# A change to a kernel

A Trainium2 kernel in raw Bass. Each change is traced through the code before it is run; then its result is given, and at the end why.

## The inputs

From the reference program:

~~~python
kernel_name = 'mk_conv_preact_d1_conv_nchw256_r4_664ca6'
_drawn_inputs = setup_inputs
def setup_inputs(seed: int=0):
    np.random.seed(seed)
    _w = jnp.asarray
    def _rec_inputs():
        import jax
        import jax.numpy as jnp
        _gk = jax.random.key(seed)
        x = -0.0003929 + 0.9999 * jax.random.normal(jax.random.fold_in(_gk, 1), (16, 64, 16, 16), jnp.float32)
        return x
    x = _rec_inputs()
    def _L0_conv_setup():
        import jax, jax.numpy as jnp
        import numpy as np
        HEADS = 8
        DIM_HEAD = 16
        DIM = 64
        HIDDEN = HEADS * DIM_HEAD
        EPS = 1e-05
        def group_norm(x, w, b, groups, eps=EPS):
            B, C, H, W = x.shape
            xg = x.reshape(B, groups, C // groups, H, W)
            mu = xg.mean(axis=(2, 3, 4), keepdims=True)
            var = xg.var(axis=(2, 3, 4), keepdims=True)
            xg = (xg - mu) * jax.lax.rsqrt(var + eps)
            x = xg.reshape(B, C, H, W)
            return x * w[None, :, None, None] + b[None, :, None, None]
        key = jax.random.key(seed)
        ks = jax.random.split(key, 4)
        B, H, W = (16, 16, 16)
        x = jax.random.normal(ks[0], (B, DIM, H, W), dtype=jnp.float32)
        qkv_w = jax.random.normal(ks[1], (3 * HIDDEN, DIM), dtype=jnp.float32) * 0.02
        qkv_b = jnp.zeros((3 * HIDDEN,), dtype=jnp.float32)
        out_w = jax.random.normal(ks[2], (DIM, HIDDEN), dtype=jnp.float32) * 0.02
        out_b = jnp.zeros((DIM,), dtype=jnp.float32)
        gn1_w = jnp.ones((DIM,), dtype=jnp.float32)
        gn1_b = jnp.zeros((DIM,), dtype=jnp.float32)
        gn2_w = jnp.ones((DIM,), dtype=jnp.float32)
        gn2_b = jnp.zeros((DIM,), dtype=jnp.float32)
        return {'x': x, 'gn1_w': gn1_w, 'gn1_b': gn1_b, 'qkv_w': qkv_w, 'qkv_b': qkv_b, 'out_w': out_w, 'out_b': out_b, 'gn2_w': gn2_w, 'gn2_b': gn2_b}
    _L0_conv_all = _L0_conv_setup()
    _L0_conv_in = {k: v for k, v in _L0_conv_all.items() if k in ('gn1_w', 'gn1_b', 'qkv_w', 'qkv_b', 'out_w', 'out_b', 'gn2_w', 'gn2_b')}
    del _L0_conv_all
    return {'x': x, 'L0_conv_gn1_w': _L0_conv_in['gn1_w'], 'L0_conv_gn1_b': _L0_conv_in['gn1_b'], 'L0_conv_qkv_w': _L0_conv_in['qkv_w'], 'L0_conv_qkv_b': _L0_conv_in['qkv_b'], 'L0_conv_out_w': _L0_conv_in['out_w'], 'L0_conv_out_b': _L0_conv_in['out_b'], 'L0_conv_gn2_w': _L0_conv_in['gn2_w'], 'L0_conv_gn2_b': _L0_conv_in['gn2_b']}
def setup_inputs(seed=0):
    import zlib
    import numpy as np
    out = dict(_drawn_inputs(seed))
    spreads = {'L0_conv_gn1_w': (1.0, 0.6),
     'L0_conv_gn1_b': (0.0, 0.507),
     'L0_conv_qkv_b': (0.0, 0.1),
     'L0_conv_out_b': (0.0, 0.1),
     'L0_conv_gn2_w': (1.0, 0.2),
     'L0_conv_gn2_b': (0.0, 0.1)}
    factors = {'L0_conv_qkv_w': 3.233}
    for name, (base, spread) in spreads.items():
        noise = np.random.default_rng([zlib.crc32(name.encode()), seed]).standard_normal(out[name].shape)
        drawn = base * np.exp(spread * noise) if base else spread * noise
        out[name] = jnp.asarray(drawn.astype(out[name].dtype))
    for name, factor in factors.items():
        out[name] = (out[name] * factor).astype(out[name].dtype)
    return out
~~~

## The kernel

This version passes the check below.

~~~python
import numpy as np
import concourse.bass as bass
import concourse.mybir as mybir
from contextlib import ExitStack
F32 = mybir.dt.float32
F32R = mybir.dt.float32r
ALU = mybir.AluOpType
ACT = mybir.ActivationFunctionType
AX = mybir.AxisListType
IMAGES, CHANNELS, SIDE = 16, 64, 16
PIX = SIDE * SIDE
HEADS, DIM = 8, 16
HIDDEN = HEADS * DIM
PAIRS = IMAGES // 2
P = 2 * CHANNELS
CHUNKS = PIX // 128
BLOCKS = 2 * CHUNKS
GROUPS = 32
GROUP_CH = CHANNELS // GROUPS
EPS = 1e-5
QSCALE = DIM ** -0.5
GROUPED = ((0, 2), (2, 5), (5, 8))
DIRECT = 2
DMA = 16
GN1_W, GN1_B, OUT_B, GN2_W, GN2_B, PARAMS = range(6)
CENTER, AVG_IMAGE, HEAD_MASK, MATRICES = range(4)
def attention_kernel(nc, x, params, weights, b_qkv, matrices, out):
    ctx = ExitStack()
    with ctx:
        def sb(name, shape, dt=F32):
            return ctx.enter_context(nc.sbuf_tensor(name, shape, dt))
        def sem(name):
            return ctx.enter_context(nc.semaphore(name))
        x_sb = sb("x_sb", [P, PAIRS, PIX])
        par_avg = sb("par_avg", [P, PARAMS + P])
        par, avg_group = par_avg[:, 0:PARAMS], par_avg[:, PARAMS:PARAMS + P]
        mats = sb("mats", [P, MATRICES, P])
        w_all = sb("w_all", [P, 3 * HIDDEN + CHANNELS])
        w_f, wo_sb = w_all[:, 0:3 * HIDDEN], w_all[:, 3 * HIDDEN:]
        w_hi = sb("w_hi", [P, 3 * HIDDEN], F32R)
        w_lo = sb("w_lo", [P, 3 * HIDDEN], F32R)
        brow = sb("brow", [P, 3 * HIDDEN])
        bsplit = sb("bsplit", [P, 3 * HIDDEN], F32R)
        ones = sb("ones", [P, 512], F32R)
        xstat = sb("xstat", [P, PAIRS, 6])
        xmv = sb("xmv", [P, PAIRS, 2])
        dev = sb("dev", [P, PAIRS])
        dev2 = sb("dev2", [P, PAIRS])
        gvar = sb("gvar", [P, PAIRS])
        pow_in = sb("pow_in", [P, PAIRS, 2])
        rstd = sb("rstd", [P, PAIRS, 2])
        minus_half = sb("minus_half", [P, 2 * PAIRS])
        coef_a = sb("coef_a", [P, PAIRS])
        mean_a = sb("mean_a", [P, PAIRS])
        coef_b = sb("coef_b", [P, PAIRS])
        coef_p = sb("coef_p", [P, PAIRS])
        mean_r = sb("mean_r", [P, PAIRS])
        rest0 = sb("rest0", [P, PAIRS])
        xn = sb("xn", [P, 2, PIX])
        split = sb("split", [P, 2, 2, PIX], F32R)
        xt = sb("xt", [P, 2, 2, PIX], F32R)
        kmx = sb("kmx", [128, BLOCKS * HEADS])
        ek = sb("ek", [128, 2, BLOCKS * HIDDEN])
        tree = sb("tree", [128, BLOCKS * HEADS, 8])
        tree2 = sb("tree2", [128, BLOCKS * HEADS, 4])
        tree3 = sb("tree3", [128, BLOCKS * HEADS, 2])
        ks = sb("ks", [128, 2, BLOCKS * HEADS])
        rks = sb("rks", [128, BLOCKS * HEADS])
        vs = sb("vs", [128, 2, BLOCKS * HIDDEN])
        nqmax = sb("nqmax", [HIDDEN, 2, 2])
        eq = sb("eq", [HIDDEN, 2, 2, PIX])
        qs = sb("qs", [HIDDEN, 2, 2])
        rq = sb("rq", [HIDDEN, 2, 2])
        ctxm = sb("ctxm", [HIDDEN, 2, HIDDEN])
        fold = sb("fold", [HIDDEN, 2, 2, CHANNELS])
        ostat = sb("ostat", [P, 6])
        omv = sb("omv", [P, 2, 2])
        cdev = sb("cdev", [P, 2])
        msq = sb("msq", [P, 2])
        ve = sb("ve", [P, 2])
        orstd = sb("orstd", [P, 2])
        obc = sb("obc", [P, 1])
        tm = sb("tm", [P, 2])
        coef_q = sb("coef_q", [P, 2])
        coef_r = sb("coef_r", [P, 2])
        tt = sb("tt", [P, 2, PIX])
        res = sb("res", [P, 2, PIX])
        def bank(name, shape):
            return ctx.enter_context(nc.psum_tensor(name, shape, F32))
        kv_ps = [bank(f"kv_ps{u}", [128, BLOCKS, 2, HEADS, DIM]) for u in range(2)]
        q_ps = bank("q_ps", [128, 2, PIX])
        c_ps = bank("c_ps", [128, 512])
        o_ps = [bank(f"o_ps{u}", [128, 512]) for u in range(2)]
        MEAN, VAR = PIX, PIX + 1
        ctx_ps = c_ps[:, 0:2 * HIDDEN]
        fold_ps = c_ps[:, 2 * HIDDEN:2 * HIDDEN + 2 * CHANNELS]
        gavg_banks = (o_ps[0], o_ps[1], o_ps[1])
        x_in = [sem(f"x_in{n}") for n in range(len(GROUPED))]
        par_in, mats_in, w_in, b_in = (sem(n) for n in ("par_in", "mats_in", "w_in", "b_in"))
        b_zero = sem("b_zero")
        ones_ready = sem("ones_ready")
        w_step = sem("w_step")
        w_ready = sem("w_ready")
        b_step = sem("b_step")
        b_ready = sem("b_ready")
        obc_done, obc_ready = sem("obc_done"), sem("obc_ready")
        xstat_ready, xmv_ready, gavg_done = sem("xstat_ready"), sem("xmv_ready"), sem("gavg_done")
        gn_step, pow_ready, rstd_ready = sem("gn_step"), sem("pow_ready"), sem("rstd_ready")
        coef_ready = sem("coef_ready")
        xn_ready, hi_ready, lo_ready = sem("xn_ready"), sem("hi_ready"), sem("lo_ready")
        xt_in = [sem(f"xt_in{u}") for u in range(2)]
        image1_done, kv_done, q_done = sem("image1_done"), sem("kv_done"), sem("q_done")
        kmax_ready, ksub_ready, kexp_ready = sem("kmax_ready"), sem("ksub_ready"), sem("kexp_ready")
        tree_step = sem("tree_step")
        ksum_ready, rks_ready, vs_ready = sem("ksum_ready"), sem("rks_ready"), sem("vs_ready")
        qmax_ready, qexp_ready, rq_ready = sem("qmax_ready"), sem("qexp_ready"), sem("rq_ready")
        ctx_done, ctxm_ready, fold_done, fold_ready = (
            sem("ctx_done"), sem("ctxm_ready"), sem("fold_done"), sem("fold_ready"))
        out_done, ostat_ready, omv_ready = sem("out_done"), sem("ostat_ready"), sem("omv_ready")
        cen_done, cdev_ready, msq_ready = sem("cen_done"), sem("cdev_ready"), sem("msq_ready")
        var_done, ve_ready, gn2_step, gn2_ready = (
            sem("var_done"), sem("ve_ready"), sem("gn2_step"), sem("gn2_ready"))
        tm_ready = sem("tm_ready")
        tt_ready, res_ready = sem("tt_ready"), sem("res_ready")
        stored = [sem(f"stored{u}") for u in range(2)]
        def at(j, u, lag):
            return 2 * j + u + lag, (u + lag) % 2, j + (u + lag) // 2
        def rows(image):
            return slice(image * CHANNELS, (image + 1) * CHANNELS)
        def there(p):
            return not isinstance(p, int) or 0 <= p < PAIRS
        def stacked(p):
            return not isinstance(p, int) or DIRECT <= p < PAIRS
        def wait(eng, semaphore, value):
            if not isinstance(value, int) or value > 0:
                eng.wait_ge(semaphore, value)
        def run_pipeline(eng, step, first, steady, last):
            a, b = steady if LOOPS else (last + 1, last + 1)
            for i in range(first, a):
                step(i // 2, i % 2)
            if b > a:
                with eng.Fori(a // 2, b // 2) as j:
                    for i in (a, a + 1):
                        step(j + (i // 2 - a // 2), i % 2)
            for i in range(b, last + 1):
                step(i // 2, i % 2)
        def group_of(p):
            return next(g for g, (a, b) in enumerate(GROUPED) if p < b) if isinstance(p, int) else len(GROUPED) - 1
        def of(tensor, p):
            return tensor[:, bass.ds(p, 1)]
        block = ctx.enter_context(nc.Block())
        @block.sync
        def _(sp):
            x_pair = x.rearrange("(p b) c n -> p (b c) n", b=2)
            o_pair = out.rearrange("(p b) c n -> p (b c) n", b=2)
            for n, (a, b) in enumerate(GROUPED):
                sp.dma_start(x_sb[:, a:b, :], x_pair[a:b].rearrange("p c n -> c p n")).then_inc(x_in[n], DMA)
            def stack(j, u):
                p, r, h = at(j, u, 2)
                if not stacked(p):
                    return
                wait(sp, hi_ready, p - 1)
                wait(sp, q_done, p - 1)
                for part in range(2):
                    if part:
                        wait(sp, lo_ready, p - 1)
                    for image in range(2):
                        sp.dma_start(xt[rows(part), r, image, :].bitcast(F32),
                                     split[rows(image), r, part, :].bitcast(F32)).then_inc(xt_in[r], DMA)
            def store(j, u):
                p, r, h = at(j, u, -3)
                if not there(p):
                    return
                wait(sp, res_ready, p + 1)
                sp.dma_start(o_pair[p], res[:, r, :]).then_inc(stored[r], DMA)
            def step(j, u):
                stack(j, u)
                store(j, u)
            run_pipeline(sp, step, 0, (4, 6), PAIRS + 2)
            for u in range(2):
                sp.wait_ge(stored[u], DMA * PAIRS // 2)
        @block.gpsimd
        def _(pool):
            nc.gpsimd.memset(brow[:], 0.0).then_inc(b_zero, 1)
            nc.gpsimd.memset(minus_half[:], -0.5)
            nc.gpsimd.memset(ones[:].bitcast(F32), 1.0).then_inc(ones_ready, 1)
            def group_rstd(g):
                a, b = GROUPED[g]
                pool.wait_ge(pow_ready, g + 1)
                nc.gpsimd.tensor_tensor(
                    rstd[:, a:b, :], pow_in[:, a:b, :],
                    minus_half[:, 2 * a:2 * b].rearrange("p (a t) -> p a t", t=2),
                    ALU.pow).then_inc(rstd_ready, 1)
            def low_part(j, u):
                p, r, h = at(j, u, 2)
                if not stacked(p):
                    return
                wait(pool, hi_ready, p - 1)
                nc.gpsimd.tensor_tensor(split[:, r, 1, :], xn[:, r, :], split[:, r, 0, :].bitcast(F32),
                                        ALU.subtract).then_inc(lo_ready, 1)
            def key_sums(j, u):
                p, r, h = at(j, u, 0)
                if not there(p):
                    return
                wait(pool, kexp_ready, p + 1)
                wait(pool, tree_step, 3 * p)
                e = ek[:, r, :].rearrange("p (g d) -> p g d", d=DIM)
                nc.gpsimd.tensor_tensor(tree[:], e[:, :, 0:8], e[:, :, 8:16], ALU.add).then_inc(tree_step, 1)
                pool.wait_ge(tree_step, 3 * p + 1)
                nc.gpsimd.tensor_tensor(tree2[:], tree[:, :, 0:4], tree[:, :, 4:8],
                                        ALU.add).then_inc(tree_step, 1)
                pool.wait_ge(tree_step, 3 * p + 2)
                wait(pool, ksum_ready, p)
                nc.gpsimd.tensor_tensor(tree3[:], tree2[:, :, 0:2], tree2[:, :, 2:4],
                                        ALU.add).then_inc(tree_step, 1)
                pool.wait_ge(tree_step, 3 * p + 3)
                wait(pool, rks_ready, p - 1)
                nc.gpsimd.tensor_tensor(ks[:, r, :], tree3[:, :, 0], tree3[:, :, 1],
                                        ALU.add).then_inc(ksum_ready, 1)
            def gn2_coefficients(j, u):
                p, r, h = at(j, u, -3)
                if not there(p):
                    return
                wait(pool, ve_ready, p + 1)
                wait(pool, tm_ready, p + 1)
                wait(pool, tt_ready, p - 1)
                nc.gpsimd.tensor_tensor(orstd[:, r:r + 1], ve[:, r:r + 1], minus_half[:, 0:1],
                                        ALU.pow).then_inc(gn2_step, 1)
                pool.wait_ge(gn2_step, 2 * p + 1)
                nc.gpsimd.tensor_tensor(coef_q[:, r:r + 1], orstd[:, r:r + 1], par[:, GN2_W:GN2_W + 1],
                                        ALU.mult).then_inc(gn2_step, 1)
                pool.wait_ge(gn2_step, 2 * p + 2)
                nc.gpsimd.tensor_scalar(coef_r[:, r:r + 1], tm[:, r:r + 1], coef_q[:, r:r + 1],
                                        of(rest0, p), ALU.mult, ALU.add).then_inc(gn2_ready, 1)
            def step(j, u):
                low_part(j, u)
                gn2_coefficients(j, u)
                key_sums(j, u)
            pool.wait_ge(par_in, DMA)
            pool.wait_ge(ones_ready, 1)
            group_rstd(0)
            pool.wait_ge(w_step, 2)
            nc.gpsimd.tensor_tensor(w_lo[:], w_f, w_hi[:].bitcast(F32), ALU.subtract).then_inc(w_ready, 1)
            group_rstd(1)
            key_sums(0, 0)
            low_part(0, 0)
            group_rstd(2)
            run_pipeline(pool, step, 1, (4, 6), PAIRS + 2)
        @block.scalar
        def _(act):
            act.dma_start(par_avg[:], params).then_inc(par_in, DMA)
            act.dma_start(w_all[:], weights).then_inc(w_in, DMA)
            act.wait_ge(b_zero, 1)
            act.dma_start(brow[0:33:32, :], b_qkv).then_inc(b_in, DMA)
            act.dma_start(mats[:], matrices).then_inc(mats_in, DMA)
            act.preload_act_table(ACT.Exp)
            def split_weights():
                act.wait_ge(w_step, 1)
                nc.scalar.activation(w_hi[:], w_f[:], ACT.Copy).then_inc(w_step, 1)
            def affine(j, u):
                p, r, h = at(j, u, 3)
                if not there(p):
                    return
                wait(act, coef_ready, group_of(p) + 1)
                if stacked(p - 2):
                    wait(act, lo_ready, p - 3)
                else:
                    wait(act, q_done, p - 1)
                nc.scalar.activation(xn[:, r, :], x_sb[:, p, :], ACT.Identity, bias=of(coef_b, p),
                                     scale=of(coef_a, p)).then_inc(xn_ready, 1)
            def high_part(j, u):
                p, r, h = at(j, u, 3)
                if not stacked(p):
                    return
                wait(act, xn_ready, p + 1)
                wait(act, xt_in[r], 4 * DMA * (h - 1))
                nc.scalar.activation(split[:, r, 0, :], xn[:, r, :], ACT.Copy).then_inc(hi_ready, 1)
            def key_exp(j, u):
                p, r, h = at(j, u, 0)
                if not there(p):
                    return
                wait(act, ksub_ready, p + 1)
                nc.scalar.activation(ek[:, r, :], ek[:, r, :], ACT.Exp).then_inc(kexp_ready, 1)
            def query_exp(j, u):
                p, r, h = at(j, u, 0)
                if not there(p):
                    return
                wait(act, qmax_ready, p + 1)
                wait(act, out_done, p - 1)
                wait(act, rq_ready, p - 1)
                for image in range(2):
                    last = nc.scalar.activation(eq[:, r, image, :], q_ps[:, image, :], ACT.Exp,
                                                bias=nqmax[:, r, image:image + 1],
                                                accum_out=qs[:, r, image:image + 1])
                last.then_inc(qexp_ready, 1)
            def fold_copy(j, u):
                p, r, h = at(j, u, -1)
                if not there(p):
                    return
                wait(act, fold_done, p + 1)
                wait(act, rq_ready, p + 1)
                wait(act, out_done, p - 1)
                for image in range(2):
                    last = nc.scalar.activation(fold[:, r, image, :],
                                                fold_ps[:, image * CHANNELS:(image + 1) * CHANNELS],
                                                ACT.Copy, scale=rq[:, r, image:image + 1])
                last.then_inc(fold_ready, 1)
            def normalise(j, u):
                p, r, h = at(j, u, -3)
                if not there(p):
                    return
                wait(act, gn2_ready, p + 1)
                wait(act, res_ready, p - 1)
                nc.scalar.activation(tt[:, r, :], o_ps[r][:, 0:PIX], ACT.Identity,
                                     bias=coef_r[:, r:r + 1], scale=coef_q[:, r:r + 1]).then_inc(tt_ready, 1)
            def step(j, u):
                key_exp(j, u)
                normalise(j, u)
                query_exp(j, u)
                fold_copy(j, u)
                affine(j, u)
                high_part(j, u)
            affine(-2, 1)
            split_weights()
            affine(-1, 0)
            key_exp(0, 0)
            query_exp(0, 0)
            affine(-1, 1)
            high_part(-1, 1)
            affine(0, 0)
            high_part(0, 0)
            run_pipeline(act, step, 1, (4, 6), PAIRS + 2)
        @block.tensor
        def _(pe):
            def warm_up(count):
                for n in range(count):
                    nc.tensor.matmul(c_ps[:], ones[:, 0:128], ones[:], start=True, stop=True)
            def group_average(g):
                a, b = GROUPED[g]
                pe.wait_ge(xmv_ready, g + 1)
                wait(pe, coef_ready, g if g == 2 else 0)
                nc.tensor.matmul(gavg_banks[g][:, 0:2 * (b - a)], avg_group,
                                 xmv[:, a:b, :], start=True, stop=True).then_inc(gavg_done, 1)
            def keys_values(j, u):
                p, r, h = at(j, u, 1)
                if not stacked(p):
                    return
                wait(pe, xt_in[r], 4 * DMA * (h)   )
                wait(pe, vs_ready, p - 1)
                for image in range(2):
                    for chunk in range(CHUNKS):
                        nc.tensor.matmul(kv_ps[r][:, image * CHUNKS + chunk, :, :, :], ones[:, 0:128],
                                         bsplit[:, HIDDEN:3 * HIDDEN], start=(chunk == 0), stop=False,
                                         skip_group_check=True)
                    for chunk in range(CHUNKS):
                        pixels = xt[:, r, image, chunk * 128:(chunk + 1) * 128]
                        for w in (w_hi, w_lo):
                            ins = nc.tensor.matmul(kv_ps[r][:, image * CHUNKS + chunk, :, :, :], pixels,
                                                   w[:, HIDDEN:3 * HIDDEN], start=False,
                                                   stop=(chunk == CHUNKS - 1 and w is w_lo),
                                                   skip_group_check=True)
                ins.then_inc(kv_done, 1)
            def queries(j, u):
                p, r, h = at(j, u, 1)
                if not stacked(p):
                    return
                wait(pe, xt_in[r], 4 * DMA * (h)   )
                wait(pe, qexp_ready, p)
                nc.tensor.matmul(q_ps[:, :, :], bsplit[:, 0:HIDDEN],
                                 ones[:].rearrange("p (i n) -> p i n", i=2), start=True, stop=False,
                                 skip_group_check=True)
                for w in (w_hi, w_lo):
                    ins = nc.tensor.matmul(q_ps[:, :, :], w[:, 0:HIDDEN], xt[:, r, :, :], start=False,
                                           stop=(w is w_lo), skip_group_check=True)
                ins.then_inc(q_done, 1)
            def context(j, u):
                p, r, h = at(j, u, -1)
                if not there(p):
                    return
                wait(pe, vs_ready, p + 1)
                wait(pe, fold_ready, p)
                for blk in range(BLOCKS):
                    image, chunk = divmod(blk, CHUNKS)
                    cols = slice(blk * HIDDEN, (blk + 1) * HIDDEN)
                    ins = nc.tensor.matmul(ctx_ps[:, image * HIDDEN:(image + 1) * HIDDEN],
                                           vs[:, r, cols], ek[:, r, cols],
                                           start=(blk == 0), stop=(chunk == CHUNKS - 1), skip_group_check=True)
                ins.then_inc(ctx_done, 1)
            def folds(j, u):
                p, r, h = at(j, u, -1)
                if not there(p):
                    return
                wait(pe, ctxm_ready, p + 1)
                for image in range(2):
                    ins = nc.tensor.matmul(fold_ps[:, image * CHANNELS:(image + 1) * CHANNELS],
                                           ctxm[:, image, :], wo_sb[:], start=False, stop=True,
                                           skip_group_check=True)
                ins.then_inc(fold_done, 1)
            def outputs(j, u):
                p, r, h = at(j, u, -2)
                if not there(p):
                    return
                wait(pe, fold_ready, p + 1)
                wait(pe, tt_ready, p - 1)
                for image in range(2):
                    ins = nc.tensor.matmul(o_ps[r][image * CHANNELS:(image + 1) * CHANNELS, 0:PIX],
                                           fold[:, r, image, :], eq[:, r, image, :], start=True, stop=True)
                ins.then_inc(out_done, 1)
            def centre(j, u):
                p, r, h = at(j, u, -2)
                if not there(p):
                    return
                wait(pe, omv_ready, p + 1)
                nc.tensor.matmul(o_ps[r][:, MEAN:MEAN + 1], mats[:, CENTER, :], omv[:, r, 0:1],
                                 start=True, stop=True).then_inc(cen_done, 1)
            def variance(j, u):
                p, r, h = at(j, u, -3)
                if not there(p):
                    return
                wait(pe, msq_ready, p + 1)
                nc.tensor.matmul(o_ps[r][:, VAR:VAR + 1], mats[:, AVG_IMAGE, :], msq[:, r:r + 1],
                                 start=True, stop=True).then_inc(var_done, 1)
            def step(j, u):
                outputs(j, u)
                variance(j, u)
                context(j, u)
                keys_values(j, u)
                folds(j, u)
                centre(j, u)
                queries(j, u)
            def direct_keys_values(p):
                pe.wait_ge(xn_ready, p + 1)
                pe.wait_ge(w_step, 1)
                for image in (1, 0):
                    for chunk in range(CHUNKS):
                        ins = nc.tensor.matmul(kv_ps[p][:, image * CHUNKS + chunk, :, :, :],
                                               xn[rows(image), p, chunk * 128:(chunk + 1) * 128],
                                               w_f[rows(image), HIDDEN:3 * HIDDEN], start=(chunk == 0),
                                               stop=False, skip_group_check=True)
                    if image == 1:
                        ins.then_inc(image1_done, 1)
            def direct_bias(p):
                pe.wait_ge(b_ready, 1)
                for blk in range(BLOCKS):
                    if blk == CHUNKS:
                        pe.wait_ge(image1_done, 2 * p + 1)
                    ins = nc.tensor.matmul(kv_ps[p][:, blk, :, :, :], ones[:, 0:128],
                                           bsplit[:, HIDDEN:3 * HIDDEN], start=False,
                                           stop=(blk % CHUNKS == CHUNKS - 1), skip_group_check=True)
                ins.then_inc(kv_done, 1)
            def direct_queries_1(p):
                wait(pe, qexp_ready, p)
                nc.tensor.matmul(q_ps[:, 1, :], w_f[rows(1), 0:HIDDEN], xn[rows(1), p, :],
                                 start=True, stop=False, skip_group_check=True).then_inc(image1_done, 1)
            def direct_queries_0(p):
                pe.wait_ge(image1_done, 2 * p + 2)
                nc.tensor.matmul(q_ps[:, 0, :], w_f[rows(0), 0:HIDDEN], xn[rows(0), p, :],
                                 start=False, stop=False, skip_group_check=True)
                nc.tensor.matmul(q_ps[:, :, :], bsplit[:, 0:HIDDEN],
                                 ones[:].rearrange("p (i n) -> p i n", i=2), start=False, stop=True,
                                 skip_group_check=True).then_inc(q_done, 1)
            pe.wait_ge(ones_ready, 1)
            warm_up(WARM[0])
            pe.wait_ge(par_in, DMA)
            group_average(0)
            warm_up(WARM[1])
            direct_keys_values(0)
            direct_bias(0)
            direct_queries_1(0)
            group_average(1)
            direct_queries_0(0)
            warm_up(WARM[2])
            direct_keys_values(1)
            direct_bias(1)
            warm_up(WARM[3])
            group_average(2)
            pe.wait_ge(mats_in, DMA)
            pe.wait_ge(coef_ready, 1)
            nc.tensor.matmul(o_ps[0][:, 0:1], mats[:, CENTER, :], par[:, OUT_B:OUT_B + 1],
                             start=True, stop=True).then_inc(obc_done, 1)
            direct_queries_1(1)
            direct_queries_0(1)
            warm_up(WARM[4])
            pe.wait_ge(w_ready, 1)
            step(0, 1)
            pe.wait_ge(coef_ready, len(GROUPED))
            pe.wait_ge(obc_ready, 1)
            run_pipeline(pe, step, 2, (3, 7), PAIRS + 2)
        @block.vector
        def _(dve):
            def raw_stats(g, first, last):
                dve.wait_ge(x_in[g], DMA)
                for p in range(first, last):
                    nc.vector.bn_stats(xstat[:, p, :], x_sb[:, p, :]).then_inc(xstat_ready, 1)
            def channel_moments(g):
                a, b = GROUPED[g]
                for p in range(a, b):
                    dve.wait_ge(xstat_ready, p + 1)
                    ins = nc.vector.bn_aggr(xmv[:, p, :], xstat[:, p, :])
                ins.then_inc(xmv_ready, 1)
            def group_variance(g):
                a, b = GROUPED[g]
                avg = gavg_banks[g][:, 0:2 * (b - a)].rearrange("p (a t) -> p a t", t=2)
                s = GN_STEPS * g
                dve.wait_ge(gavg_done, g + 1)
                nc.vector.tensor_tensor(dev[:, a:b], xmv[:, a:b, 0], avg[:, :, 0],
                                        ALU.subtract).then_inc(gn_step, 1)
                dve.wait_ge(gn_step, s + 1)
                nc.vector.tensor_tensor(dev2[:, a:b], dev[:, a:b], dev[:, a:b], ALU.mult).then_inc(gn_step, 1)
                dve.wait_ge(gn_step, s + 2)
                nc.vector.tensor_tensor(gvar[:, a:b], dev2[:, a:b], avg[:, :, 1], ALU.add).then_inc(gn_step, 1)
                dve.wait_ge(gn_step, s + 3)
                nc.vector.tensor_scalar(pow_in[:, a:b, 0], gvar[:, a:b], EPS, None, ALU.add)
                nc.vector.tensor_scalar(pow_in[:, a:b, 1], gvar[:, a:b], 1.0 + EPS, EPS * EPS,
                                        ALU.mult, ALU.add).then_inc(pow_ready, 1)
            def group_coefficients(g):
                a, b = GROUPED[g]
                avg = gavg_banks[g][:, 0:2 * (b - a)].rearrange("p (a t) -> p a t", t=2)
                s = GN_STEPS * g
                dve.wait_ge(rstd_ready, g + 1)
                dve.wait_ge(par_in, DMA)
                nc.vector.tensor_scalar(coef_a[:, a:b], rstd[:, a:b, 1], par[:, GN1_W:GN1_W + 1], None,
                                        ALU.mult).then_inc(gn_step, 1)
                nc.vector.tensor_scalar(coef_p[:, a:b], rstd[:, a:b, 0], 1.0, None, ALU.add)
                nc.vector.tensor_tensor(mean_r[:, a:b], rstd[:, a:b, 0], avg[:, :, 0],
                                        ALU.mult).then_inc(gn_step, 1)
                dve.wait_ge(gn_step, s + 5)
                nc.vector.tensor_tensor(mean_a[:, a:b], coef_a[:, a:b], avg[:, :, 0],
                                        ALU.mult).then_inc(gn_step, 1)
                nc.vector.tensor_scalar(rest0[:, a:b], mean_r[:, a:b], -1.0, par[:, GN2_B:GN2_B + 1],
                                        ALU.mult, ALU.add)
                dve.wait_ge(gn_step, s + 6)
                nc.vector.tensor_scalar(coef_b[:, a:b], mean_a[:, a:b], -1.0, par[:, GN1_B:GN1_B + 1],
                                        ALU.mult, ALU.add).then_inc(coef_ready, 1)
            def prepare_weights():
                dve.wait_ge(w_in, DMA)
                nc.vector.tensor_scalar(w_f[:, 0:HIDDEN], w_f[:, 0:HIDDEN], QSCALE, None,
                                        ALU.mult).then_inc(w_step, 1)
            def scale_bias():
                dve.wait_ge(b_in, DMA)
                nc.vector.tensor_scalar(brow[:, 0:HIDDEN], brow[:, 0:HIDDEN], QSCALE, None,
                                        ALU.mult).then_inc(b_step, 1)
            def bias_high():
                dve.wait_ge(b_step, 1)
                nc.vector.tensor_copy(bsplit[:], brow[:]).then_inc(b_step, 1)
            def bias_low():
                dve.wait_ge(b_step, 2)
                nc.vector.tensor_tensor(bsplit[32:33, :], brow[32:33, :], bsplit[32:33, :].bitcast(F32),
                                        ALU.subtract).then_inc(b_ready, 1)
            def keys_of(r):
                return kv_ps[r][:, :, 0, :, :]
            def values_of(r):
                return kv_ps[r][:, :, 1, :, :]
            def per_head(t):
                return t.rearrange("p (b g d) -> p b g d", b=BLOCKS, g=HEADS)
            def spread(t):
                return t.rearrange("p (b g) -> p b g", b=BLOCKS).unsqueeze(3).broadcast_to(
                    [128, BLOCKS, HEADS, DIM])
            def key_max(j, u):
                p, r, h = at(j, u, 0)
                if not there(p):
                    return
                wait(dve, kv_done, p + 1)
                wait(dve, ksub_ready, p)
                nc.vector.tensor_reduce(kmx[:], keys_of(r), AX.X, ALU.max).then_inc(kmax_ready, 1)
            def key_shift(j, u):
                p, r, h = at(j, u, 0)
                if not there(p):
                    return
                wait(dve, kmax_ready, p + 1)
                wait(dve, ctx_done, p - 1)
                nc.vector.tensor_tensor(per_head(ek[:, r, :]), keys_of(r), spread(kmx[:]),
                                        ALU.subtract).then_inc(ksub_ready, 1)
            def query_max(j, u):
                p, r, h = at(j, u, 0)
                if not there(p):
                    return
                wait(dve, q_done, p + 1)
                nc.vector.tensor_reduce(nqmax[:, r, :], q_ps[:, :, :], AX.X, ALU.max,
                                        negate=True).then_inc(qmax_ready, 1)
            def key_norm(j, u):
                p, r, h = at(j, u, -1)
                if not there(p):
                    return
                wait(dve, ksum_ready, p + 1)
                wait(dve, vs_ready, p)
                nc.vector.reciprocal(rks[:], ks[:, r, :]).then_inc(rks_ready, 1)
            def scale_values(j, u):
                p, r, h = at(j, u, -1)
                if not there(p):
                    return
                wait(dve, rks_ready, p + 1)
                wait(dve, ctx_done, p - 1)
                nc.vector.tensor_tensor(per_head(vs[:, r, :]), values_of(r), spread(rks[:]),
                                        ALU.mult).then_inc(vs_ready, 1)
            def mask_context(j, u):
                p, r, h = at(j, u, -1)
                if not there(p):
                    return
                wait(dve, qexp_ready, p + 1)
                wait(dve, fold_ready, p - 1)
                nc.vector.reciprocal(rq[:, r, :], qs[:, r, :]).then_inc(rq_ready, 1)
                wait(dve, ctx_done, p + 1)
                wait(dve, fold_done, p)
                nc.vector.tensor_tensor(ctxm[:], ctx_ps.rearrange("p (i d) -> p i d", i=2),
                                        mats[:, HEAD_MASK, :].unsqueeze(1).broadcast_to([P, 2, HIDDEN]),
                                        ALU.mult).then_inc(ctxm_ready, 1)
            def output_stats(j, u):
                p, r, h = at(j, u, -2)
                if not there(p):
                    return
                wait(dve, out_done, p + 1)
                wait(dve, omv_ready, p)
                nc.vector.bn_stats(ostat[:], o_ps[r][:, 0:PIX]).then_inc(ostat_ready, 1)
            def output_moments_waits(j, u):
                p, r, h = at(j, u, -2)
                if not there(p):
                    return
                wait(dve, ostat_ready, p + 1)
                wait(dve, tm_ready, p - 1)
            def output_moments(j, u):
                p, r, h = at(j, u, -2)
                if not there(p):
                    return
                nc.vector.bn_aggr(omv[:, r, :], ostat[:]).then_inc(omv_ready, 1)
            def deviation(j, u):
                p, r, h = at(j, u, -3)
                if not there(p):
                    return
                wait(dve, obc_ready, 1)
                wait(dve, cen_done, p + 1)
                nc.vector.tensor_tensor(cdev[:, r:r + 1], o_ps[r][:, MEAN:MEAN + 1], obc[:],
                                        ALU.add).then_inc(cdev_ready, 1)
            def squared_deviation(j, u):
                p, r, h = at(j, u, -3)
                if not there(p):
                    return
                wait(dve, cdev_ready, p + 1)
                nc.vector.scalar_tensor_tensor(out=msq[:, r:r + 1], in0=cdev[:, r:r + 1],
                                               scalar=cdev[:, r:r + 1], in1=omv[:, r, 1:2],
                                               op0=ALU.mult, op1=ALU.add).then_inc(msq_ready, 1)
                nc.vector.tensor_tensor(tm[:, r:r + 1], cdev[:, r:r + 1], omv[:, r, 0:1],
                                        ALU.subtract).then_inc(tm_ready, 1)
            def variance_eps(j, u):
                p, r, h = at(j, u, -3)
                if not there(p):
                    return
                wait(dve, var_done, p + 1)
                nc.vector.tensor_scalar(ve[:, r:r + 1], o_ps[r][:, VAR:VAR + 1], EPS, None, ALU.add).then_inc(ve_ready, 1)
            def finish(j, u):
                p, r, h = at(j, u, -3)
                if not there(p):
                    return
                wait(dve, tt_ready, p + 1)
                wait(dve, stored[r], DMA * h)
                nc.vector.scalar_tensor_tensor(out=res[:, r, :], in0=x_sb[:, p, :], scalar=of(coef_p, p),
                                               in1=tt[:, r, :], op0=ALU.mult,
                                               op1=ALU.add).then_inc(res_ready, 1)
            def step(j, u):
                key_max(j, u)
                deviation(j, u)
                key_norm(j, u)
                squared_deviation(j, u)
                scale_values(j, u)
                variance_eps(j, u)
                key_shift(j, u)
                query_max(j, u)
                mask_context(j, u)
                output_stats(j, u)
                output_moments_waits(j, u)
                finish(j, u)
                output_moments(j, u)
            raw_stats(0, 0, 2)
            channel_moments(0)
            group_variance(0)
            prepare_weights()
            scale_bias()
            group_coefficients(0)
            bias_high()
            raw_stats(1, 2, 3)
            bias_low()
            raw_stats(1, 3, 5)
            channel_moments(1)
            key_max(0, 0)
            group_variance(1)
            key_shift(0, 0)
            query_max(0, 0)
            group_coefficients(1)
            raw_stats(2, 5, 8)
            channel_moments(2)
            group_variance(2)
            dve.wait_ge(obc_done, 1)
            nc.vector.tensor_copy(obc[:], o_ps[0][:, 0:1]).then_inc(obc_ready, 1)
            step(0, 1)
            group_coefficients(2)
            run_pipeline(dve, step, 2, (4, 8), PAIRS + 2)
GN_STEPS = 6
LOOPS = True
WARM = (6, 7, 4, 2, 4)
def kernel(**inputs):
    import concourse.bacc as bacc
    from concourse.bass_utils import run_bass_kernel_spmd
    arr = {k: np.ascontiguousarray(v) for k, v in inputs.items()}
    names = ("gn1_w", "gn1_b", "out_b", "gn2_w", "gn2_b")
    params = np.stack([np.concatenate([arr["L0_conv_" + n]] * 2) for n in names], axis=1)
    c = np.arange(P)
    group = (c[:, None] // GROUP_CH == c[None, :] // GROUP_CH) / GROUP_CH
    image = (c[:, None] // CHANNELS == c[None, :] // CHANNELS) / CHANNELS
    heads = c[:, None] // DIM == c[None, :] // DIM
    matrices = np.stack([np.eye(P) - image, image, heads], axis=1).astype(np.float32)
    data = {
        "x": arr["x"].reshape(IMAGES, CHANNELS, PIX),
        "params": np.concatenate([params, group.astype(np.float32)], axis=1),
        "weights": np.concatenate([np.concatenate([arr["L0_conv_qkv_w"].T] * 2), arr["L0_conv_out_w"].T], axis=1),
        "b_qkv": np.stack([arr["L0_conv_qkv_b"]] * 2),
        "matrices": matrices,
    }
    nc = bacc.Bacc("TRN2", target_bir_lowering=False, num_devices=1)
    args = [nc.dram_tensor(n + "_dram", a.shape, mybir.dt.from_np(a.dtype), kind="ExternalInput").ap()
            for n, a in data.items()]
    out = nc.dram_tensor("out_dram", (IMAGES, CHANNELS, PIX), F32, kind="ExternalOutput").ap()
    attention_kernel(nc, *args, out)
    r = run_bass_kernel_spmd(nc, [{n + "_dram": a for n, a in data.items()}], core_ids=[0])
    return r.results[0]["out_dram"].reshape(IMAGES, CHANNELS, SIDE, SIDE)
~~~

## The check

Each version is built for the chip and then run in the instruction-level simulator with its race detector on. The run must end, and the outputs must be finite and agree with the reference within bounds. A version can fail by a data race, a semaphore race, a deadlock, NaN or inf, wrong values, a read of memory that it has not written, or a refusal by the build. The simulator fills memory that was never written with NaN and refuses most reads of bytes that still belong to an earlier tile. The race detector takes semaphore waits and drains, with what follows from them, as order. Queue order serves between TensorE's matmuls and transposes, except in the row-tile case below; on another engine it does not order a compute instruction's write after an earlier compute instruction's read, whatever the distance. It also counts as data races, when nothing orders them, two engines on one PSUM bank and 32-partition quadrant, reads included; two matmuls from different row tiles of one tiling mode into one bank and quadrant; and two Pool instructions in which different Q7 cores both read or both write the same 16 partitions, the cores being counted from each operand's start partition. A wait on an engine's compute instruction covers its earlier compute instructions. Most reads of SBUF or PSUM bytes last written under another tensor's name are refused, padding included.

## Change 1, to the kernel above

~~~diff
--- before.py
+++ after.py
@@ -244,8 +244,9 @@
             group_rstd(1)
             key_sums(0, 0)
             low_part(0, 0)
+            step(0, 1)
             group_rstd(2)
-            run_pipeline(pool, step, 1, (4, 6), PAIRS + 2)
+            run_pipeline(pool, step, 2, (4, 6), PAIRS + 2)
         @block.scalar
         def _(act):
             act.dma_start(par_avg[:], params).then_inc(par_in, DMA)
@@ -473,19 +474,20 @@
             direct_keys_values(1)
             direct_bias(1)
             warm_up(WARM[3])
+            direct_queries_1(1)
+            direct_queries_0(1)
+            warm_up(WARM[4])
+            pe.wait_ge(w_ready, 1)
+            step(0, 1)
             group_average(2)
             pe.wait_ge(mats_in, DMA)
             pe.wait_ge(coef_ready, 1)
             nc.tensor.matmul(o_ps[0][:, 0:1], mats[:, CENTER, :], par[:, OUT_B:OUT_B + 1],
                              start=True, stop=True).then_inc(obc_done, 1)
-            direct_queries_1(1)
-            direct_queries_0(1)
-            warm_up(WARM[4])
-            pe.wait_ge(w_ready, 1)
-            step(0, 1)
+            pe.wait_ge(obc_ready, 1)
+            step(1, 0)
             pe.wait_ge(coef_ready, len(GROUPED))
-            pe.wait_ge(obc_ready, 1)
-            run_pipeline(pe, step, 2, (3, 7), PAIRS + 2)
+            run_pipeline(pe, step, 3, (3, 7), PAIRS + 2)
         @block.vector
         def _(dve):
             def raw_stats(g, first, last):
@@ -686,14 +688,25 @@
             key_shift(0, 0)
             query_max(0, 0)
             group_coefficients(1)
-            raw_stats(2, 5, 8)
+            raw_stats(2, 5, 6)
+            dve.wait_ge(mats_in, DMA)
+            step(0, 1)
+            raw_stats(2, 6, 8)
             channel_moments(2)
-            group_variance(2)
+            key_max(1, 0)
             dve.wait_ge(obc_done, 1)
             nc.vector.tensor_copy(obc[:], o_ps[0][:, 0:1]).then_inc(obc_ready, 1)
-            step(0, 1)
+            group_variance(2)
+            key_norm(1, 0)
+            scale_values(1, 0)
+            key_shift(1, 0)
+            query_max(1, 0)
             group_coefficients(2)
-            run_pipeline(dve, step, 2, (4, 8), PAIRS + 2)
+            mask_context(1, 0)
+            output_stats(1, 0)
+            output_moments_waits(1, 0)
+            output_moments(1, 0)
+            run_pipeline(dve, step, 3, (4, 8), PAIRS + 2)
 GN_STEPS = 6
 LOOPS = True
 WARM = (6, 7, 4, 2, 4)
~~~

### Trace

1. The diff, in order.
   - Pool: `step(0, 1)` moves ahead of `group_rstd(2)`, and the pipeline starts at 2. It touches `lo_ready`, `tree_step`, `ksum_ready` and `rstd_ready`.
   - PE: `direct_queries_1(1)`, `direct_queries_0(1)`, the warm-up and `step(0, 1)` move ahead of `group_average(2)` and the obc matmul. `step(1, 0)` is unrolled ahead of the `coef_ready` 3 wait, and the pipeline starts at 3. It touches q_ps, c_ps, kv_ps, o_ps[0] and o_ps[1].
   - DVE: `raw_stats(2, ...)` is split at 6. A `mats_in` wait and `step(0, 1)` come between the parts. The parts of step(1, 0) are spread around the obc copy, `group_variance(2)` and `group_coefficients(2)`. The pipeline starts at 3.

2. Pool. In step(0,1), `low_part` has p=3 and waits hi_ready 2, the gn2 part has p=-2 and returns, and `key_sums` has p=1 and waits kexp_ready 2, tree_step 3 and ksum_ready 1. Does any of these need group 2? On ACT, `affine` p=2 waits coef_ready 2 and q_done 1. `affine` p=3 waits coef_ready 2 and q_done 2. `high_part` p=3 waits xt_in[1] for 0. Then `key_exp` p=1 waits ksub_ready 2. All of them belong to group 1 or earlier, so Pool reaches `group_rstd(2)`, provided q_done 2 and ksub_ready 2 arrive.

3. q_done 2. PE now issues `direct_queries_1(1)` after `direct_bias(1)`; it waits qexp_ready 1. ACT's `query_exp(0,0)` waits qmax_ready 1, which DVE's `query_max(0, 0)` gives before its `group_coefficients(1)`. This no longer passes through xmv_ready 3.

4. DVE step(0,1), with real numbers.
   - key_max p=1: kv_done 2, ksub_ready 1.
   - key_norm p=0: ksum_ready 1.
   - scale_values p=0: rks_ready 1.
   - key_shift p=1: kmax_ready 2.
   - query_max p=1: q_done 2.
   - mask_context p=0: qexp_ready 1 and ctx_done 1.

   PE step(0,1) gives ctx_done 1 once vs_ready is 1, after w_ready 1 from Pool, whose w_lo subtraction comes earlier. PE `keys_values` p=2 waits xt_in[0] 64. SP sends those four copies after hi_ready 1, q_done 1 and lo_ready 1. `queries` p=2 waits qexp_ready 2, which needs qmax_ready 2; DVE gives that before mask_context. `folds` p=0 waits ctxm_ready 1. No cycle.

5. Does mask_context still have its matrices? Formerly the obc_done wait implied mats_in through PE. Now `dve.wait_ge(mats_in, DMA)` stands directly before DVE's step(0,1), and 16 is the full DMA count. The read of `mats[:, HEAD_MASK, :]` is covered.

6. Group 2. DVE then runs `raw_stats(2, 6, 8)`; xstat_ready continues 6, 7, 8 and channel_moments waits 6, 7, 8. Its last `bn_aggr` raises xmv_ready to 3. PE `group_average(2)` waits xmv_ready 3 and coef_ready 2, so the old group 1 averages in o_ps[1] have had their last reader, mean_a, which precedes coef_b. The obc matmul overwrites o_ps[0] column 0 after coef_ready 1, likewise after group 0's readers.

7. DVE `key_max(1, 0)`, p=2, waits kv_done 3 before it can copy obc, while PE waits obc_ready before step(1,0). kv_done 3 comes from PE step(0,1), which is earlier, so this is no cycle. kmx was last read by key_shift p=1, and the function waits ksub_ready 2.

8. PE step(1,0) before coef_ready 3: which banks does it write? `at(1,0,-2)` gives p=0, r=0, so outputs write o_ps[0] only; centre writes o_ps[0] column 256. DVE meanwhile reads group 2's average in o_ps[1], another bank. The obc copy of o_ps[0] is closed by obc_ready. Outputs p=1, which would write o_ps[1], come in pipeline step 3, after `pe.wait_ge(coef_ready, len(GROUPED))`. mean_a is awaited through gn_step 18 before coef_b, so the averages are finished with.

9. The other banks in step(1,0).
   - c_ps: context p=1 waits vs_ready 2 and fold_ready 1, so DVE's mask and ACT's fold_copy for p=0 are over. DVE's ctxm write for p=1 waits ctx_done 2 and fold_done 1; PE folds wait ctxm_ready 2.
   - kv_ps[1]: keys_values p=3 waits xt_in[1] 64 and vs_ready 2, after key_shift p=1 in DVE's order.
   - q_ps: queries p=3 wait qexp_ready 3.

10. DVE between the two group 2 parts. `group_variance(2)` needs gavg_done 3, which PE posts before its obc_ready wait. key_norm p=1 needs ksum_ready 2 from Pool's moved step, which is ahead of group_rstd(2). scale_values p=1 needs rks_ready 2. key_shift p=2 overwrites ek[:,0] after ctx_done 1; Pool's read for p=0 is covered by ksum_ready 1, already awaited. query_max p=2 waits q_done 3, given in PE step(0,1). nqmax row 0 is free, since q_done 3 follows qexp_ready 2.

11. `group_coefficients(2)` waits rstd_ready 3. Pool has passed step(0,1) without needing anything later from DVE, and pow_ready 3 is posted. gn_step: groups 0 and 1 leave 12, variance makes 15, coefficients 18; waits 13, 14, 15, 17 and 18 match, and nothing else increments it in between.

12. The tail of step(1,0). mask_context p=1 waits qexp_ready 2 and ctx_done 2. output_stats p=0 waits out_done 1, from fold_ready 1. output_moments p=0 raises omv_ready to 1, which centre p=0 needs. ACT `query_exp` p=2 waits qmax_ready 3, out_done 1 and rq_ready 1; all arrive. ACT `fold_copy` p=1 needs rq_ready 2 and fold_done 2, which do not wait on it. `affine` p=5 needs coef_ready 3, posted before DVE's mask. The parts left out of DVE's list (deviation, squared_deviation, variance_eps, finish) have p=-1 and would return at once.

13. Loop bounds. PE: first=3, a=3, b=7, so the head range is empty. The loop has j=1,2 with (j,1),(j+1,0), giving steps 3 to 6, then 7 to 10. DVE: step 3, loop 4 to 7, then 8 to 10. Pool: 2, 3, loop 4 to 5, then 6 to 10. No step is repeated or missed, so the semaphore totals agree. The xt_in counts stay unambiguous: SP's p=4 copies need q_done 3 and hi_ready 3, which follow both the PE and ACT waits for 64.

14. Every new order closes. The Trainium skill's PSUM page makes two engines on one bank and quadrant a collision, so the riskiest new access is PE step(1,0) writing o_ps before group 2's coefficients exist. It lands in o_ps[0], closed by `pe.wait_ge(obc_ready, 1)`, while o_ps[1] stays behind the coef_ready 3 wait. The arithmetic and operands are unchanged. The forecast is a pass.

Verdict before the run: it passes the check (chance of passing: 93 in 100).

### Result

The version passed the check.

## Why change 1 passed

A near version failed with a data race:

~~~text
RaceCondition: Single-core race (core 0)
READ(mats) without proper synchronization with prior op WRITE(mats) that updates mats_in to 16, but this READ only waited on mats_in >= 0. The prior op is SDMA packets on HWDGE queue of Activation (qActDynamicHW) engines 0,1,2,3,4,5,6,7,8,9,10,11,12,13,14,15 (#3 on engine 0).
Prior Instruction I-308 : ACT DMACopy out=[dt.float32@mats_set:[[384, 128], [1, 384]]] in=[dt.float32@matrices_dram_set:[[384, 128], [1, 384]]] queue=qActDynamicHW mode=Copy oob_is_err=True cce_op=AluOpType.bypass single_packet=False ant_dge_precooked=True  update:S[mats_in]+=16
[cut]
~~~

From that version to this one:

~~~diff
--- before.py
+++ after.py
@@ -690,4 +690,5 @@
             group_coefficients(1)
             raw_stats(2, 5, 6)
+            dve.wait_ge(mats_in, DMA)
             step(0, 1)
             raw_stats(2, 6, 8)
~~~

The easiest place to break is the first read of `mats[:, HEAD_MASK, :]` in DVE's `mask_context` for p=0. In the kernel before the change, `dve.wait_ge(obc_done, 1)` stood before `step(0, 1)`. PE raises `obc_done` from a matmul issued after `pe.wait_ge(mats_in, DMA)`, so that wait also carried the arrival of `mats`.

Change 1 moves `step(0, 1)` ahead of the `obc_done` wait on DVE. On PE, too, the `mats_in` wait now comes after `step(0, 1)`, so `ctx_done` carries nothing about `mats`. The new `dve.wait_ge(mats_in, DMA)`, directly before `step(0, 1)`, supplies the order for this and every later mask read on DVE.

The near version lacks only that line. Its message names `READ(mats)` against the Activation queue's DMA into `mats`, with the reader having waited only on `mats_in >= 0`. It does not print the reading instruction; `mask_context` at p=0 on DVE is the likely one. The rule comes from the message and from the Trainium skill's DMA page: data has landed only once the full increment of 16 has arrived.

The remaining reordering holds. `step(1, 0)` on PE writes `o_ps[0]` after `obc_ready`, and group 2's averages in `o_ps[1]` stay untouched until `coef_ready` is 3.

On a chip. No chip run of this version is shown, and a pass in the simulator leaves that open.

The trace in hindsight. The forecast was right. Step 5 decided it: it found that the old `obc_done` wait had implied `mats_in` through PE, and that the new wait replaces it before the mask read. The near version's race confirms that link. The recounts agree: `gn_step` goes from 12 to 15 to 18 in group 2, `xt_in` reaches 64 per slot for p=2 and p=3, and PE's loop covers steps 3 to 6. The pass settles, for the simulator, the doubts over a cycle through `key_max(1, 0)` and over group 2's averages in `o_ps[1]`. Step 14 names the `o_ps` write as the riskiest access; the run shows the `mats` read as the one that fails when its line is missing.

To carry over. When work moves ahead of a wait on one engine, list what that wait carried indirectly through another engine, including DMA arrivals such as `mats`, and check that each first read still has a wait for them.
